# A change to a kernel

A Trainium2 kernel in raw Bass. Each change is traced through the code before it is run; then its result is given, and at the end why.

## The inputs

The reference program's inputs, by name, type and shape:

~~~text
L0_attn_x: float32 [16, 256, 128]
L0_attn_ln_g: float32 [128]
L0_attn_ln_b: float32 [128]
L0_attn_w_qkv: float32 [1024, 128]
L0_attn_w_out: float32 [128, 512]
L0_ffn_router_w: float32 [128, 8]
L0_ffn_router_b: float32 [8]
L0_ffn_sw1: float32 [128, 256]
L0_ffn_sb1: float32 [256]
L0_ffn_sw2: float32 [256, 128]
L0_ffn_sb2: float32 [128]
L0_ffn_rw1: float32 [8, 128, 256]
L0_ffn_rb1: float32 [8, 256]
L0_ffn_rw2: float32 [8, 256, 128]
L0_ffn_rb2: float32 [8, 128]
L1_attn_ln_w: float32 [128]
L1_attn_ln_b: float32 [128]
L1_attn_uv_w: float32 [640, 128]
L1_attn_uv_b: float32 [640]
L1_attn_gamma: float32 [2, 128]
L1_attn_beta: float32 [2, 128]
L1_attn_w: float32 [127]
L1_attn_o_w: float32 [128, 256]
L1_attn_o_b: float32 [128]
L1_ffn_gate_w: float32 [32, 128]
L1_ffn_gate_bias: float32 [32]
L1_ffn_expert_gate: float32 [32, 64, 128]
L1_ffn_expert_up: float32 [32, 64, 128]
L1_ffn_expert_down: float32 [32, 128, 64]
L1_ffn_shared_gate: float32 [128, 128]
L1_ffn_shared_up: float32 [128, 128]
L1_ffn_shared_down: float32 [128, 128]
~~~

## The kernel

This version passes the check below. Parts that the changes do not touch are left out, as marked.

~~~python
from contextlib import ExitStack
import numpy as np
import concourse.bass as bass
from concourse import mybir
F32 = mybir.dt.float32
F32R = mybir.dt.float32r
BF16 = mybir.dt.bfloat16
ALU = mybir.AluOpType
ACT = mybir.ActivationFunctionType
AX_X = mybir.AxisListType.X
P = 128
SEQS, SEQ, D = 16, 256, 128
G = 2
TOK = G * SEQ
TILES = TOK // P
STEPS = SEQS // G
LAST = STEPS - 1
HEADS, DH, WINDOW = 8, 64, 128
PAIRS = HEADS // 2
UNITS = PAIRS * G
E0, HID0 = 8, 256
# ... lines 22 to 24 left out
GE = 256
RING = 4
EPS = 1e-5
MASKED = -3.0e38
# ... lines 29 to 35 left out
class Event:
    def __init__(self, sem, per_step, unit=1):
        self.sem, self.per_step, self.unit = sem, per_step, unit
    @property
    def one(self):
        return self.sem, self.unit
    def at(self, s, i=None):
        done = s * self.per_step + (self.per_step if i is None else i + 1)
        return self.sem, done * self.unit
class Chain:
    def __init__(self, sem):
        self.sem, self.count = sem, 0
    def one(self):
        self.count += 1
        return self.sem, 1
    def last(self):
        return self.sem, self.count
class Waits:
    def __init__(self, engine):
        self.engine, self.met = engine, {}
    def wait_ge(self, sem, value):
        if value > self.met.get(sem, 0):
            self.met[sem] = value
            self.engine.wait_ge(sem, value)
def two_layers(nc, A, out):
    pe, act, dve, pool, sp = nc.tensor, nc.scalar, nc.vector, nc.gpsimd, nc.sync
    with ExitStack() as ctx:
        def sb(name, shape, dt=F32):
            return ctx.enter_context(nc.sbuf_tensor(name, shape, dt))
        def semaphore(name):
            return ctx.enter_context(nc.semaphore("s_" + name))
        def event(name, per_step=1, unit=1):
            return Event(semaphore(name), per_step, unit)
# ... lines 69 to 75 left out
        wide = sb("wide", [P, PAIRS, TOK])
# ... lines 77 to 94 left out
        wo1 = weight("wo1", [P, 2, D])
        sd = weight("sd", [P, P])
        ed = weight("ed", [P, CH1, D])
        relb = weight("relb", [P, 2, SEQ], bass.AP(tensor=A["wext"].tensor, offset=0,
                                                   ap=[[1, P], [P, 2], [1, SEQ]]))
        tri = weight("tri", [P, E0, E0], A["tri"].partition_broadcast(P))
        rw0 = sb("rw0", [P, 2, E0], F32R)
        wqk, wv = sb("wqk", [P, 2, HEADS * DH], F32R), sb("wv", [P, 2, HEADS * DH], F32R)
        uvw = sb("uvw", [P, 2, 5 * P], F32R)
        sgu = sb("sgu", [P, 2, 2, P], F32R)
        eg = sb("eg", [P, 2, CH1, P], F32R)
        eu = sb("eu", [P, 2, CH1, P], F32R)
        ident = sb("ident", [P, P])
        short_ident = sb("short_ident", [P, P], BF16)
        mask = sb("mask", [P, 2, P], BF16)
        half_power = sb("half_power", [P, 2, TILES])
        x1 = sb("x1", [P, TILES, D])
        x1s = sb("x1s", [P, TILES, D])
        y1r = sb("y1r", [P, TILES, D])
        y0r = sb("y0r", [P, TILES, D])
        stats = sb("stats", [P, 2, TILES, 6])
        mv = sb("mv", [P, 2, TILES, 2])
        ve = sb("ve", [P, 2, 2, TILES])
        rstd = sb("rstd", [P, 2, 2, TILES])
        shift = sb("shift", [P, 2, 2, TILES])
        yc = [sb("yc0", [P, 2, TOK], F32R), sb("yc1", [P, 2, TOK], F32R)]
        zc = sb("zc", [P, 2, TOK], F32R)
        lg0 = sb("lg0", [P, TILES, E0])
# ... lines 123 to 132 left out
        qr = sb("qr", [P, PAIRS, TOK])
        kr = sb("kr", [P, PAIRS, TOK])
        vr = sb("vr", [P, TILES, HEADS, DH])
        nmax = sb("nmax", [P, 3, 4])
        pw = sb("pw", [P, 2, 4, SEQ])
# ... lines 138 to 142 left out
        hid = pw[:, :, :, :].rearrange("p r (a b) k -> p (r a) (b k)", b=2)
# ... lines 144 to 169 left out
        kk = [(pw[:, 0, :, :] if s else qks[:, :, :].rearrange("p a (b k) -> p (a b) k", k=SEQ)).rearrange(
            "p (g j) k -> p g j k", g=G) for s in range(STEPS)]
        qa1, qs1 = qka, qks
        vrow = [rtmp[:, g, :].rearrange("p (b e) -> p b e", e=GE) for g in range(G)]
        gu = sb("gu", [P, 2, TOK])
        y1f = [pw[:, 1, 2:4, :].rearrange("p a k -> p (a k)") if s else gu[:, 0, :] for s in range(STEPS)]
# ... lines 176 to 179 left out
        ps = ctx.enter_context(nc.psum_tensor("ps", [P, 8, 512], F32))
# ... lines 181 to 183 left out
        def bank(k):
            return ps[:, k, :]
        SCORE_RING = (2, 3, 4, 5, 6)
        VALUE_BANK = 1
        TURN_BANKS = (0, 7)
# ... lines 189 to 192 left out
        def score_bank(u, par):
            return SCORE_RING[(2 * u + par) % 5]
        def pt_of(u):
            return pt2 if u % 3 == 2 else pt[:, u % 3, :, :]
        def affine(s, i):
            return qa1[:, i, :] if s else bank((6, 2)[i])
        def columns0(s):
            return yc[0 if s == 0 else 1]
        def columns1(s):
            return yc[1 if s == LAST else 0]
        LOADED = {n: semaphore("w_" + n) for n in weights}
        X = [event("x_even", 1, 16), event("x_odd", 1, 16)]
        OUT = event("out", 1, 16)
        SCRATCH0, SCRATCH1, SCRATCH2 = (event(n, 1, 16) for n in ("scratch0", "scratch1", "scratch2"))
        DEN_WIDE = event("den_wide", 2, 16)
        WB = [semaphore(f"wb{k}") for k in range(RING)]
        STAGED = [semaphore(f"staged{k}") for k in range(2)]
        CONSTANTS, IDENT, SHORT_IDENT = event("constants"), event("ident"), event("short_ident")
        VARIANCE, RSTD = [event("variance0"), event("variance1")], [event("rstd0"), event("rstd1")]
        SHIFT = [event("shift0"), event("shift1")]
        Y0_ROWS, Z0_ROWS, Y1_ROWS, Z1_ROWS = (event(n) for n in ("y0_rows", "z0_rows", "y1_rows", "z1_rows"))
        Y0_TURNED, Z0_TURNED, Y1_TURNED, Z1_TURNED = (event(n) for n in (
            "y0_turned", "z0_turned", "y1_turned", "z1_turned"))
        Y0_HIGH, Y0_LOW, Y1_COLS, Y1_HIGH, Y1_LOW = (event(n) for n in (
            "y0_high", "y0_low", "y1_cols", "y1_high", "y1_low"))
        Z0_HIGH, Z0_COLS, Z0_LOW, Z1_HIGH, Z1_COLS, Z1_LOW = (event(n) for n in (
            "z0_high", "z0_cols", "z0_low", "z1_high", "z1_cols", "z1_low"))
        WQK_SPLIT, WV_SPLIT, UVW_SPLIT = event("wqk_split"), event("wv_split"), event("uvw_split")
        PROJECTED, SWAPPED, STRAIGHT, TURNED_K, TURNED_Q, ROPED_K, ROPED = (event(n, PAIRS) for n in (
            "projected", "swapped", "straight", "turned_k", "turned_q", "roped_k", "roped"))
        VALUES, VALUE_ROWS = event("values", TILES), event("value_rows", TILES)
        SCORES, MAXIMA, INVERTED, WEIGHED = (event(n, UNITS) for n in (
            "scores", "maxima", "inverted", "weighed"))
        OUT_COLS = event("out_cols", PAIRS)
        EXPS, TRANSPOSED, PT = (event(n, 2 * UNITS) for n in ("exps", "transposed", "pt"))
        DEN_TURNED, DEN_COPIED, NORMALISED = event("den_turned"), event("den_copied"), event("normalised", PAIRS)
        LOGITS0, LOGITS0_ROWS, LOGITS0_LESS, EXP0, WEIGHTS0, WEIGHTS0_TURNED, WT0 = (event(n) for n in (
            "logits0", "logits0_rows", "logits0_less", "exp0", "weights0", "weights0_turned", "wt0"))
        UP0, GELU, DOWN0 = (event(n, 2 * (E0 + 1)) for n in ("up0", "gelu", "down0"))
        WEIGHTED0, ADDED0 = event("weighted0", E0), event("added0", E0 - 2)
        ATTENTION_OUT, JOINED0 = event("attention_out"), event("joined0")
        LAY0, ROWS0, X1, X1S = event("lay0"), event("rows0"), event("x1"), event("x1s")
        LOGITS1, TANH1, WEIGHTS1, WEIGHTS1_TURNED, WT1 = (
            event(n) for n in ("logits1", "tanh1", "weights1", "weights1_turned", "wt1"))
        UV, UV_SILU, AFFINE, SWAPPED1, TURNED1, ROPED1 = (event(n, k) for n, k in (
            ("uv", 3), ("uv_silu", 3), ("affine", 2), ("swapped1", 2), ("turned1", 2), ("roped1", 2)))
        V1, V1_BIASED, V1_SILU, QK1, KERNEL1, KV1, GATED = (event(n, 2) for n in (
            "v1", "v1_biased", "v1_silu", "qk1", "kernel1", "kv1", "gated"))
        GATE, SILU, UP, HH_WEIGHED, DOWN = (event(n, CH1 + 1) for n in (
            "gate", "silu", "up", "hh_weighed", "down"))
        HH_POOL, HH_DVE = event("hh_pool", CH1 - 2), event("hh_dve", 2)
        GATED_OUT, LAY1, ROWS1, OUT_ROWS = event("gated_out"), event("lay1"), event("rows1"), event("out_rows")
        HIGH, LOW = event("high"), event("low", 13)
# ... lines 246 to 256 left out
        def seqs(ap):
            return ap.rearrange("p (g t) -> p g t", g=G)
        def table(rope, i):
            return spread(rope[:, i, :], [(0, G), (1, SEQ)])
        first_loads = ["cols", "wqk", "wv", "rope0", "rw0", "gw", "w1"]
        load_order = first_loads + [n for n in weights if n not in first_loads]
        def load(engine, name):
            t, src = weights[name]
            engine.dma_start(t[tuple(slice(None) for _ in t.shape)], src).then_inc(LOADED[name], 16)
        staged = [("sgu", 0)] + [(n, c) for n in ("eg", "eu") for c in range(0, CH1, 4)]
        SPLIT_RW0, SPLIT_W1, SPLIT_STAGED = 0, 1, 4
        def staging(n):
            name, c = staged[n]
            chunks = 2 if name == "sgu" else 4
            half = gu[:, n % 2, :].rearrange("p (c k) -> p c k", k=P)[:, 0:chunks, :]
            src = A["sgu"] if name == "sgu" else A[name][:, c:c + 4, :]
            parts = [sgu[:, part, :, :] if name == "sgu" else {"eg": eg, "eu": eu}[name][:, part, c:c + 4, :]
                     for part in range(2)]
            return half, src, parts
        def sp_program():
            w = Waits(sp)
            sp.dma_start(xin[:, 0, :, :], A["x"][0]).then_inc(*X[0].one)
            for n, name in enumerate(load_order):
# ... lines 280 to 282 left out
            def stage(n):
                if n >= 2:
                    w.wait_ge(*LOW.at(0, SPLIT_STAGED + n - 2))
                half, src, _ = staging(n)
                sp.dma_start(half, src).then_inc(STAGED[n % 2], 16)
# ... lines 288 to 312 left out
            def weights_layer1(s, n):
# ... lines 314 to 324 left out
                for par in range(2):
                    src = bass.AP(tensor=scratch1.tensor, offset=(4 * n + par) * TOK,
                                  ap=[[0, 64], [2 * TOK, 2], [1, TOK]])
                    sp.dma_start(wb[64 * par:64 * par + 64, 2 * k:2 * k + 2, :], src).then_inc(WB[k], 16)
            def denominators(s):
# ... lines 330 to 341 left out
                for par in range(2):
                    src = bass.AP(tensor=scratch2.tensor, offset=par * TOK,
                                  ap=[[0, 64], [2 * TOK, PAIRS], [1, TOK]])
                    sp.dma_start(wide[64 * par:64 * par + 64, :, :], src).then_inc(*DEN_WIDE.one)
# ... lines 346 to 380 left out
        def pe_program():
            w = Waits(pe)
            freed = {}
            def take(k):
                if k in freed:
                    w.wait_ge(*freed[k])
            def turn_rows(src, k, done, emptied):
                take(k)
                for t in range(TILES):
                    m = pe.transpose(bank(k)[:, t * P:(t + 1) * P], src[:, t, :], ident[:, :])
                m.then_inc(*done.one)
                freed[k] = emptied
# ... lines 393 to 408 left out
            def project(s, p, k):
                w.wait_ge(*WQK_SPLIT.at(0))
                w.wait_ge(*Z0_HIGH.at(s))
                take(k)
                for part in range(2):
                    pe.matmul(bank(k), wqk[:, part, p * P:(p + 1) * P], zc[:, 0, :], start=part == 0, stop=False)
                w.wait_ge(*Z0_LOW.at(s))
                pe.matmul(bank(k), wqk[:, 0, p * P:(p + 1) * P], zc[:, 1, :],
                          start=False, stop=True).then_inc(*PROJECTED.one)
                freed[k] = (ROPED if s else STRAIGHT).at(s, p)
            def values(s, t, k):
                w.wait_ge(*WV_SPLIT.at(0))
                take(k)
                for part in range(2):
                    pe.matmul(bank(k), zc[:, 0, t * P:(t + 1) * P], wv[:, part, :], start=part == 0, stop=False)
# ... lines 424 to 437 stand in the diff
                    for par, b in enumerate(banks):
                        rows = slice(64 * par, 64 * par + 64)
                        q0 = g * SEQ + qt * P
                        m = pe.matmul(ps[:, b, qt * SEQ:(qt + 1) * SEQ], qr[rows, p, q0:q0 + P],
                                      kr[rows, p, g * SEQ:(g + 1) * SEQ], start=False, stop=True,
                                      skip_group_check=True)
                m.then_inc(*SCORES.one)
                for par, b in enumerate(banks):
                    freed[b] = EXPS.at(s, 2 * u + par)
            def turn(s, u, par):
                k = TURN_BANKS[par]
                w.wait_ge(*EXPS.at(s, 2 * u + par))
                take(k)
                for j in range(4):
                    kt, qt = j // 2, j % 2
                    m = pe.transpose(bank(k)[:, j * P:(j + 1) * P],
# ... lines 454 to 459 stand in the diff
                w.wait_ge(*VALUE_ROWS.at(s, 2 * g + 1))
                if g == 0:
                    take(b)
                for kt in range(2):
                    for par in range(2):
                        m = pe.matmul(bank(b)[64 * par:64 * par + 64, g * SEQ:(g + 1) * SEQ],
                                      vr[:, 2 * g + kt, 2 * p + par, :],
                                      pt_of(u)[:, 4 * par + 2 * kt:4 * par + 2 * kt + 2, :].rearrange(
                                          "p q k -> p (q k)"), start=kt == 0, stop=kt == 1)
                m.then_inc(*WEIGHED.one)
                freed[b] = OUT_COLS.at(s, p)
            def weigh_pair(s, p):
                for g in range(G):
                    weigh(s, G * p + g)
            def turn_denominators(s, k):
                w.wait_ge(*INVERTED.at(s))
                take(k)
                for t in range(TILES):
                    m = pe.transpose(bank(k)[0:HEADS, t * P:(t + 1) * P], rden[:, t, :], ident[:, :])
                m.then_inc(*DEN_TURNED.one)
                freed[k] = DEN_COPIED.at(s)
            def logits0(s, k):
                w.wait_ge(*Y0_LOW.at(s))
                w.wait_ge(*LOW.at(0, SPLIT_RW0))
                take(k)
                for t in range(TILES):
                    c, rows = 2 * E0 * t, slice(t * P, (t + 1) * P)
                    pe.matmul(bank(k)[:, c:c + 2 * E0], columns0(s)[:, 0, rows],
                              rw0[:, :, :].rearrange("p a e -> p (a e)"), start=True, stop=False,
                              skip_group_check=True)
                    m = pe.matmul(bank(k)[:, c:c + E0], columns0(s)[:, 1, rows], rw0[:, 0, :],
                                  start=False, stop=True, skip_group_check=True)
                m.then_inc(*LOGITS0.one)
                freed[k] = LOGITS0_ROWS.at(s)
            def turn_weights0(s, k):
                w.wait_ge(*WEIGHTS0.at(s))
                take(k)
                for t in range(TILES):
                    m = pe.transpose(bank(k)[0:E0, t * P:(t + 1) * P], wr0[:, :, t], ident[:, :])
                m.then_inc(*WEIGHTS0_TURNED.one)
                freed[k] = WT0.at(s)
            def up0(s, e):
                for c in range(2):
                    up0_half(s, e, c)
            def up0_half(s, e, c):
                w.wait_ge(*LOW.at(0, SPLIT_W1 + 2))
                w.wait_ge(*Y0_LOW.at(s))
                n = 2 * place0(e) + c
                k = UPS0[n % 2]
                take(k)
                long_product(k, w1[:, 0, e, c * P:(c + 1) * P], w1[:, 1, e, c * P:(c + 1) * P],
                             columns0(s)).then_inc(*UP0.one)
                freed[k] = GELU.at(s, n)
            def down0(s, e):
                w.wait_ge(LOADED["w2"], 16)
                k = ACC if e == E0 else DOWNS0[e % 2]
                for c in range(2):
                    n = 2 * place0(e) + c
                    w.wait_ge(*GELU.at(s, n))
                    if c == 0:
                        take(k)
                    pe.matmul(bank(k), w2[:, e, c, :], hid[:, n % 4, :], start=c == 0,
                              stop=c == 1 and e < E0).then_inc(*DOWN0.one)
                freed[k] = JOINED0.at(s) if e == E0 else WEIGHTED0.at(s, e)
# ... lines 524 to 529 left out
            def rows0(s, k):
                w.wait_ge(*LAY0.at(s))
                take(k)
                for t in range(TILES):
                    m = pe.transpose(bank(k)[:, t * P:(t + 1) * P], lay[:, t * P:(t + 1) * P], ident[:, :])
                m.then_inc(*ROWS0.one)
                freed[k] = X1.at(s)
            def rows1(s, k):
                w.wait_ge(*LAY1.at(s))
                take(k)
                for t in range(TILES):
                    m = pe.transpose(bank(k)[:, t * P:(t + 1) * P], lay[:, t * P:(t + 1) * P], ident[:, :])
                m.then_inc(*ROWS1.one)
                freed[k] = OUT_ROWS.at(s)
            def logits1(s, k):
                w.wait_ge(LOADED["gw"], 16)
                w.wait_ge(*Y1_COLS.at(s))
                take(k)
# ... lines 548 to 551 left out
                freed[k] = TANH1.at(s)
            def turn_weights1(s, k):
                w.wait_ge(*WEIGHTS1.at(s))
                take(k)
                for t in range(TILES):
                    m = pe.transpose(bank(k)[0:E1, t * P:(t + 1) * P], wr1[:, t, :], ident[:, :])
                m.then_inc(*WEIGHTS1_TURNED.one)
                freed[k] = WT1.at(s)
            def uv(s, c, i, k):
                w.wait_ge(*UVW_SPLIT.at(0))
                w.wait_ge(*Z1_LOW.at(s))
                take(k)
                for part in range(2):
                    pe.matmul(bank(k), uvw[:, part, c * P:(c + 1) * P], zc[:, 0, :], start=part == 0, stop=False)
                pe.matmul(bank(k), uvw[:, 0, c * P:(c + 1) * P], zc[:, 1, :],
                          start=False, stop=True).then_inc(*UV.one)
                freed[k] = UV_SILU.at(s, i)
            def v1(s, h, k):
                take(k)
                for t in range(2):
                    tt = 2 * h + t
                    half, rows = bank(k)[:, t * GE:(t + 1) * GE], slice(tt * P, (tt + 1) * P)
                    pe.matmul(half, zc[:, 0, rows], uvw[:, 0, 3 * P:5 * P], start=True, stop=False)
                    pe.matmul(half, zc[:, 0, rows], uvw[:, 1, 3 * P:5 * P], start=False, stop=False)
                    m = pe.matmul(half, zc[:, 1, rows], uvw[:, 0, 3 * P:5 * P], start=False, stop=True)
                m.then_inc(*V1.one)
                freed[k] = V1_BIASED.at(s, h)
            def qk1(s, g, k):
                w.wait_ge(*ROPED1.at(s, 1))
                take(k)
# ... lines 582 to 586 left out
                freed[k] = KERNEL1.at(s, g)
            def kv1(s, g, k):
                w.wait_ge(*KERNEL1.at(s, g))
                w.wait_ge(*V1_SILU.at(s, 1))
                take(k)
# ... lines 592 to 597 left out
                freed[k] = GATED.at(s, g)
            def up1(s, c):
# ... lines 600 to 602 left out
                gate, upw = [[sgu[:, part, n, :] if c < 0 else m[:, part, c, :] for part in range(2)]
                             for n, m in enumerate((eg, eu))]
                take(bg)
                long_product(bg, *gate, columns1(s)).then_inc(*GATE.one)
                freed[bg] = SILU.at(s, c + 1)
                take(bu)
                long_product(bu, *upw, columns1(s)).then_inc(*UP.one)
                freed[bu] = HH_WEIGHED.at(s, c + 1)
            def down1(s, c):
# ... lines 612 to 614 left out
                if c < 0:
                    take(ACC)
                pe.matmul(bank(ACC), sd[:, :] if c < 0 else ed[:, c, :], hh[(c + 1) % len(hh)], start=c < 0,
                          stop=c == CH1 - 1).then_inc(*DOWN.one)
                freed[ACC] = LAY1.at(s)
            def gated_out(s):
                w.wait_ge(LOADED["wo1"], 16)
                w.wait_ge(*GATED.at(s, 1))
                for ec in range(2):
                    m = pe.matmul(bank(ACC), wo1[:, ec, :], gu[:, ec, :], start=False, stop=False)
                m.then_inc(*GATED_OUT.one)
            def attention(s):
                first, second = s == 0, s == 1
                if first:
# ... lines 629 to 650 stand in the diff
                    if u == 4 and second:
                        turn_z1(0, score_bank(4, 1))
                    if u == 5 and second:
                        uv(0, 2, 0, 3)
# ... lines 655 to 663 stand in the diff
                    uv(0, 1, 2, 0)
                    up0(s, E0)
                else:
                    up0_half(s, 0, 0)
                if s > 1:
                    weigh_pair(s, PAIRS - 1)
                else:
                    weigh(s, 7)
                turn_denominators(s, 6)
                if second:
                    up0_half(s, 0, 0)
                up0_half(s, 0, 1)
            def experts0(s):
# ... lines 677 to 716 left out
                if s == 0:
                    scores(n, 0)
                down0(s, 7)
                if s == 0:
                    scores(n, 1)
# ... lines 722 to 756 left out
            def experts1(s):
# ... lines 758 to 804 left out
                if more:
                    scores(n, 0)
# ... lines 807 to 810 left out
                if more:
                    scores(n, 1)
                down1(x, 15)
                if not more:
                    rows1(x, 1)
            w.wait_ge(*CONSTANTS.at(0))
            w.wait_ge(*SHORT_IDENT.at(0))
# ... lines 818 to 823 left out
            for t, k in enumerate((4, 5, 4, 5)):
# ... lines 825 to 843 left out
            rows1(LAST, 4)
        def act_program():
            w = Waits(act)
            for n, name in enumerate(load_order):
# ... lines 848 to 851 left out
            def affine_cols(k, g, b, high, done):
                w.wait_ge(LOADED["cols"], 16)
                for dst, e in ((zc[:, 0, :], high), (bank(k), done)):
                    act.activation(dst, bank(k), ACT.Identity, bias=cols[:, b:b + 1],
# ... lines 856 to 875 left out
            def value_rows(s, t, k):
                w.wait_ge(*VALUES.at(s, t))
                w.wait_ge(*WEIGHED.at(s - 1))
                copy(vr[:, t, :, 0:DH], bank(k).rearrange("p (h d) -> p h d", d=DH), VALUE_ROWS)
            def exps(s, u, par):
                w.wait_ge(*MAXIMA.at(s, u))
                w.wait_ge(*(INVERTED.at(s, u - 3) if u >= 3 else INVERTED.at(s - 1)))
                if u >= 2:
                    w.wait_ge(*TRANSPOSED.at(s, 2 * (u - 2) + par))
                elif s == 1:
                    w.wait_ge(*DOWN0.at(0))
                for qt in range(2):
                    j = 2 * par + qt
                    m = act.activation(
                        pw[:, u % 2, j, :], ps[:, score_bank(u, par), qt * SEQ:(qt + 1) * SEQ], ACT.Exp,
                        bias=nmax[:, u % 3, j:j + 1], scale=1.0, accum_out=den[:, u % 3, j:j + 1])
                m.then_inc(*EXPS.one)
            def pt_copy(s, u, par):
                w.wait_ge(*TRANSPOSED.at(s, 2 * u + par))
                act.activation(pt_of(u)[:, 4 * par:4 * par + 4, :].rearrange("p a q -> p (a q)"),
                               bank(TURN_BANKS[par]), ACT.Copy).then_inc(*PT.one)
            def out_cols(s, p):
                w.wait_ge(*WEIGHED.at(s, G * p + G - 1))
                if p == PAIRS - 1 and s > 1:
# ... lines 900 to 913 left out
            def gelu_half(s, e, c):
                n = 2 * place0(e) + c
                w.wait_ge(*UP0.at(s, n))
                if n < 4:
                    w.wait_ge(*TRANSPOSED.at(s, 2 * 6 + n))
# ... lines 919 to 923 left out
            def lay1(s):
                w.wait_ge(*DOWN.at(s))
                act.activation(lay[:, :], bank(ACC), ACT.Identity, bias=cols[:, C_OB:C_OB + 1],
                               scale=1.0).then_inc(*LAY1.one)
            def normalise(layer, twice, s, dst, src, done):
                w.wait_ge(*SHIFT[layer].at(s))
                for t in range(TILES):
                    m = act.activation(dst[:, t, :], src[:, t, :], ACT.Identity,
# ... lines 932 to 953 left out
            def uv_silu(s, c, i, dst, k):
# ... lines 955 to 957 left out
                elif s == 0:
                    w.wait_ge(*WEIGHED.at(1, 5))
                act.activation(dst, bank(k), ACT.Silu, bias=cols[:, C_UVB + c:C_UVB + c + 1],
                               scale=1.0).then_inc(*UV_SILU.one)
            def affine1(s):
# ... lines 963 to 967 left out
                for i in range(2):
                    act.activation(affine(s, i), bs[:, :], ACT.Identity, bias=cols[:, C_BETA + i:C_BETA + i + 1],
# ... lines 970 to 983 left out
            def attention(s):
                first, second = s == 0, s == 1
                if second:
                    exp0(s)
                if first or second:
                    exps(s, 0, 0)
                    exps(s, 0, 1)
                for u in range(1, UNITS):
                    if u == 3 and second:
                        out_cols(s, 0)
                    exps(s, u, 0)
                    if u == 3 and second:
                        pt_copy(s, 2, 0)
                        pt_copy(s, 2, 1)
                    elif u in (3, 5, 7) and s < 2:
                        out_cols(s, u // G - 1)
                    if u == 4 and first:
                        exp0(s)
                    if u == 6 and first:
                        wt0_copy(s, score_bank(5, 1))
                    if u == 5 and second:
                        z1_cols(0, score_bank(4, 1))
                    exps(s, u, 1)
                    if u in (3, 5) and s > 1:
                        out_cols(s, u // G - 1)
                    if u == 3 and second:
                        z1_rows(0)
                if second:
# ... lines 1012 to 1029 left out
                if second:
# ... lines 1031 to 1077 left out
            def experts1(s):
# ... lines 1079 to 1106 left out
                    y1_high(s)
                for c in range(10, 15):
                    silu(x, c)
                if not more:
                    wt1_copy(s, 6)
                silu(x, 15)
                if more:
                    y1_high(s)
                    exp0(n)
                    exps(n, 0, 0)
                    exps(n, 0, 1)
                lay1(x)
            w.wait_ge(*IDENT.at(0))
            act.activation(short_ident[:, :], ident[:, :], ACT.Identity).then_inc(*SHORT_IDENT.one)
            z0_rows(0)
            y0_rows(0)
            z0_cols(0, 6)
            y0_high(0, 7)
            for t, k in enumerate((4, 5, 4, 5)):
                value_rows(0, t, k)
            for s in range(STEPS):
                attention(s)
                if s == 1:
                    experts0_and_chain1(s)
                else:
                    experts0(s)
                if s:
# ... lines 1134 to 1137 left out
        def dve_program():
            w = Waits(dve)
            def own(instruction):
                instruction.then_inc(*DVE_OWN.one())
                w.wait_ge(*DVE_OWN.last())
            def variance(layer, src):
                for t in range(TILES):
                    m = dve.bn_stats(stats[:, layer, t, :], src[:, t, :])
                own(m)
                for t in range(TILES):
                    m = dve.bn_aggr(mv[:, layer, t, :], stats[:, layer, t, :])
                own(m)
# ... lines 1150 to 1174 left out
            def split_wqk():
                w.wait_ge(LOADED["wqk"], 16)
                own(dve.tensor_copy(wqk[:, 0, :], wqk_whole))
# ... lines 1178 to 1202 left out
            def maxima(s, u):
                first, second = score_bank(u, 0), score_bank(u, 1)
                w.wait_ge(*SCORES.at(s, u))
                w.wait_ge(*(EXPS.at(s, 2 * (u - 3) + 1) if u >= 3 else EXPS.at(s - 1)))
                parts = [(first, 0, 2)] if second == first + 1 else [(first, 0, 1), (second, 1, 1)]
                for b, i, n in parts:
                    m = dve.tensor_reduce(
                        nmax[:, u % 3, 2 * i:2 * i + 2 * n],
                        ps[:, b:b + n, :].rearrange("p b (q k) -> p (b q) k", k=SEQ), AX_X, ALU.max, negate=True)
                m.then_inc(*MAXIMA.one)
            def pt_copy(s, u, par):
                if s == 1 and u == 2:
                    return
                if s == 1 and u == 3:
                    w.wait_ge(*PT.at(s, 2 * 2 + 1))
                w.wait_ge(*TRANSPOSED.at(s, 2 * u + par))
                if u >= 3:
                    w.wait_ge(*WEIGHED.at(s, u - 3))
                elif s == 1:
                    w.wait_ge(*LAY0.at(0))
                dve.tensor_copy(pt_of(u)[:, 4 * par:4 * par + 4, :].rearrange("p a q -> p (a q)"),
                                bank(TURN_BANKS[par])).then_inc(*PT.one)
            def invert(s, u):
                p, g = u // G, u % G
                w.wait_ge(*EXPS.at(s, 2 * u + 1))
                if u == 0:
                    w.wait_ge(*DEN_TURNED.at(s - 1))
                dve.reciprocal(rden[:, 2 * g:2 * g + 2, 2 * p:2 * p + 2].rearrange("p q h -> p h q"),
                               den[:, u % 3, :].rearrange("p (h q) -> p h q", q=2)).then_inc(*INVERTED.one)
            def rank(gt, eq, rk, value, n):
                other = spread(value, [(n, TILES), (0, n), (1, n)])
                self_ = spread(value, [(n, TILES), (1, n), (0, n)])
                dve.tensor_tensor(gt[:, :, :, :], other, self_, ALU.is_gt)
                own(dve.tensor_tensor(eq[:, :, :, :], other, self_, ALU.is_equal))
                own(dve.tensor_tensor(eq[:, :, :, :], eq[:, :, :, :],
                                      spread(tri[:, :, :], [(0, TILES), (E0, n), (1, n)]), ALU.mult))
                own(dve.tensor_tensor(gt[:, :, :, :], gt[:, :, :, :], eq[:, :, :, :], ALU.add))
                own(dve.tensor_reduce(rk[:, :], gt[:, :, :, :].rearrange("p t e f -> p (t e) f"),
                                      AX_X, ALU.add))
            def route0_logits(s, k):
# ... lines 1243 to 1245 left out
                own(dve.tensor_tensor(lg0[:, :, :], parts[:, :, 0, :], spread(rb0[:, :], [(0, TILES), (1, E0)]),
# ... lines 1247 to 1249 left out
            def route0_top(s):
                for t in range(TILES):
                    m = dve.max(top0[:, t, :], lg0[:, t, :])
                own(m)
                own(dve.memset(top0[:, :, 2:8], NONE))
                for t in range(TILES):
                    m = dve.match_replace(mr0[:, t, :], top0[:, t, :], lg0[:, t, :], TAKEN)
                own(m)
# ... lines 1258 to 1260 left out
            def route0_weights(s):
                w.wait_ge(*EXP0.at(s))
                w.wait_ge(*SCRATCH0.at(s - 1))
                own(dve.tensor_reduce(sm0[:, :], pr0[:, :, :], AX_X, ALU.add))
                own(dve.reciprocal(mx0[:, :], sm0[:, :]))
                own(dve.tensor_tensor(pr0[:, :, :], pr0[:, :, :], spread(mx0[:, :], [(1, TILES), (0, E0)]),
# ... lines 1267 to 1270 left out
            def weigh0(s, e):
# ... lines 1272 to 1274 left out
                if e == 0:
                    w.wait_ge(*WEIGHED.at(s))
# ... lines 1277 to 1308 left out
            def route1_scores(s):
                w.wait_ge(LOADED["gb"], 16)
                w.wait_ge(*TANH1.at(s))
                own(dve.tensor_scalar(sc1[:, :, :].rearrange("p t e -> p (t e)"), er1[:, :], 0.5, 0.5,
                                      ALU.mult, ALU.add))
                own(dve.tensor_tensor(ch1[:, :, :], sc1[:, :, :], spread(gb[:, :], [(0, TILES), (1, E1)]),
                                      ALU.add))
            def route1_groups(s):
                for i in range(TILES * GROUPS):
                    m = dve.max(top[:, i, :], flat[:, i, :])
                own(m)
                own(dve.tensor_tensor(gs1[:, :, :].rearrange("p t g -> p (t g)"),
                                      top[:, :, 0], top[:, :, 1], ALU.add))
            def route1_mask(s):
                rank(gt1, eq1, rk1, gs1[:, :, :], GROUPS)
                own(dve.tensor_scalar(gm1[:, :], rk1[:, :], 2.0, None, ALU.is_lt))
                mk = mk1[:, :, :].rearrange("p t (g e) -> p (t g) e", g=GROUPS)
                own(dve.tensor_tensor(mk, flat, spread(gm1[:, :], [(1, TILES * GROUPS), (0, E1 // GROUPS)]),
                                      ALU.mult))
                own(dve.tensor_scalar(mk1[:, :, :], mk1[:, :, :], 0.0, None, ALU.add))
            def route1_top(s):
                for t in range(TILES):
                    m = dve.max(top[:, t, :], mk1[:, t, :])
                own(m)
                for t in range(TILES):
                    m = dve.match_replace(mr1[:, t, :], top[:, t, :], mk1[:, t, :], TAKEN)
                own(m)
            def route1_weights(s):
                own(dve.tensor_tensor(mr1[:, :, :], mr1[:, :, :], mk1[:, :, :], ALU.not_equal))
                own(dve.tensor_tensor(mr1[:, :, :], mr1[:, :, :], sc1[:, :, :], ALU.mult))
                own(dve.tensor_reduce(sm1[:, :], mr1[:, :, :], AX_X, ALU.add))
                own(dve.tensor_scalar(sm1[:, :], sm1[:, :], 1e-20, None, ALU.add))
                own(dve.reciprocal(sm1[:, :], sm1[:, :]))
# ... lines 1342 to 1354 left out
            def rope1_add(s, i):
                w.wait_ge(LOADED["rope1"], 16)
                own(dve.tensor_tensor(seqs(affine(s, i)), seqs(affine(s, i)), table(rope1, 0), ALU.mult))
# ... lines 1358 to 1362 left out
            def kernel1(s, g, k):
                w.wait_ge(LOADED["relb"], 16)
                w.wait_ge(*QK1.at(s, g))
                own(dve.scalar_tensor_tensor(
# ... lines 1367 to 1397 left out
                    dve.tensor_tensor(hh[h], hh[h], sgl[:, (c + 1) % 3, :], ALU.mult).then_inc(*HH_DVE.one)
            def split_high(high, whole):
                dve.tensor_copy(high, whole).then_inc(*HIGH.one)
            def attention(s):
                first, second = s == 0, s == 1
                if first:
                    maxima(s, 0)
                    maxima(s, 1)
                    route0_logits(0, 6)
                    rope_out(s, 1, 3)
                    rope_in(s, 3, 1)
                for u in range(UNITS):
                    pt_copy(s, u, 0)
                    if u == 0 and s > 1:
                        maxima(s, 2)
                    pt_copy(s, u, 1)
                    if u == 0 and second:
                        x1_rows(0, VALUE_BANK)
                    if u == 1 and s > 1:
                        out_rows(s - 2, 1)
                    if u and u < UNITS - 2 or u == 0 and s < 2:
                        maxima(s, u + 2)
                    invert(s, u)
                    if u == 1 and second:
                        variance1(0)
                    if u == 2 and second:
                        route0_weights(s)
                        shifts(1, 0)
                    if u == 1 and first:
                        route0_top(s)
                    if u == 2 and first:
                        route0_less(s)
                    if u == 4 and first:
                        route0_weights(s)
                    if u == 5 and first:
                        variance0(1)
                    if u == 4 and second:
                        z1_low(0, score_bank(4, 1))
                    if u == 6 and second:
                        v1_bias(0, 0, 5)
                if second:
                    v1_bias(0, 1, 2)
                    variance0(2)
                if first:
                    shifts(0, 1)
            def experts0(s):
                x, n, first, more = s - 1, s + 1, s == 0, s < LAST
# ... lines 1445 to 1468 left out
                if first:
# ... lines 1470 to 1472 left out
                if first:
# ... lines 1474 to 1477 left out
                if first:
# ... lines 1479 to 1481 left out
                if first:
# ... lines 1483 to 1577 left out
            dve.wait_ge(*CONSTANTS.at(0))
# ... lines 1579 to 1598 left out
            for c in range(-1, CH1):
                weighted(LAST, c)
            out_rows(LAST, 4)
        def pool_program():
            w = Waits(pool)
            def own(instruction):
                instruction.then_inc(*POOL_OWN.one())
                w.wait_ge(*POOL_OWN.last())
            def constants():
                own(pool.memset(ident[:, :], 0.0))
                pool.affine_select(out=ident[:, :], in_=ident[:, :], compare_op=ALU.not_equal, fill=1.0,
                                   base=0, pattern=[[-1, P]], channel_multiplier=1).then_inc(*IDENT.one)
                pool.memset(half_power[:, :, :], -0.5)
                own(pool.memset(mask[:, :, :], 0.0))
                for qt, sign in enumerate((1, -1)):
                    m = pool.affine_select(out=mask[:, qt, :], in_=mask[:, qt, :], compare_op=ALU.is_ge,
                                           fill=MASKED, base=0, pattern=[[-sign, P]],
                                           channel_multiplier=sign)
                m.then_inc(*CONSTANTS.one)
            def power(layer, s):
                w.wait_ge(*VARIANCE[layer].at(s))
                pool.tensor_tensor(rstd[:, layer, :, :], ve[:, layer, :, :], half_power[:, :, :],
                                   ALU.pow).then_inc(*RSTD[layer].one)
            def rope_turn(s, p):
                h = p % 2
                w.wait_ge(LOADED["rope0"], 16)
                w.wait_ge(*SWAPPED.at(s, p))
                w.wait_ge(*SCORES.at(s - 1))
                pool.tensor_tensor(seqs(kr[:, p, :]), seqs(qks[:, h, :]), table(rope0, 1),
                                   ALU.mult).then_inc(*TURNED_K.one)
                pool.tensor_tensor(seqs(qr[:, p, :]), seqs(qks[:, h, :]), table(rope0, 3),
                                   ALU.mult).then_inc(*TURNED_Q.one)
# ... lines 1631 to 1664 left out
            def split(high, low, whole):
                own(pool.tensor_copy(high, whole))
                split_low(low, whole, high)
            def split_wv():
                w.wait_ge(LOADED["wv"], 16)
                own(pool.tensor_copy(wv[:, 0, :], wv_whole))
                pool.tensor_tensor(wv[:, 1, :], wv_whole, wv[:, 0, :].bitcast(F32),
                                   ALU.subtract).then_inc(*WV_SPLIT.one)
            def split_uvw():
                w.wait_ge(LOADED["uvw"], 16)
                own(pool.tensor_copy(uvw[:, 0, :], uvw_whole))
                pool.tensor_tensor(uvw[:, 1, :], uvw_whole, uvw[:, 0, :].bitcast(F32),
                                   ALU.subtract).then_inc(*UVW_SPLIT.one)
            def split_w1(i):
                w.wait_ge(LOADED["w1"], 16)
                rows = slice(3 * i, 3 * i + 3)
                split(w1[:, 0, rows, :], w1[:, 1, rows, :], w1_whole[:, rows, :])
            def split_staged(n):
                w.wait_ge(STAGED[n % 2], 16 * (n // 2 + 1))
                half, _, parts = staging(n)
                split(*parts, half)
# ... lines 1686 to 1768 left out
            def experts1(s):
# ... lines 1770 to 1773 left out
                    gate_hidden(x, c)
                if s + 2 < STEPS:
                    power(0, s + 2)
                gate_hidden(x, 6)
                rope1_turn(s, 0)
                gate_hidden(x, 7)
                rope1_turn(s, 1)
                for c in range(8, CH1 - 2):
                    gate_hidden(x, c)
                if s < LAST:
                    shortcut(s)
            constants()
            power(0, 0)
            split_wv()
            rope_turn(0, 0)
            rope_turn(0, 1)
            w.wait_ge(*HIGH.at(0))
            split_low(rw0[:, 1, :], rw0_whole[:, :], rw0[:, 0, :])
            for s in range(STEPS):
                attention(s)
                if s == 1:
                    experts0_and_chain1(s)
                else:
                    experts0(s)
# ... lines 1798 to 1807 left out
def shape_constants():
    f4 = np.float32
    half = np.arange(0, DH, 2).astype(np.float64)
    inv = (1.0 / 10000.0 ** (half / DH)).astype(f4).astype(np.float64)
    base = (half + 0.4 * DH) / (1.4 * DH)
    tok = np.arange(SEQ, dtype=np.float64)
    rope0 = np.zeros((P, 4, SEQ), f4)
    for part, (shift, sign, gain) in enumerate(((WINDOW, -1.0, 1.0), (2 * WINDOW, 1.0, DH ** -0.5))):
        pos = tok + shift - WINDOW
        ang = np.outer(inv, pos)
        sc = base[:, None] ** (sign * (pos - 3 * WINDOW // 2) / (WINDOW // 2)) * gain
        for head in range(2):
            rows = slice(64 * head, 64 * head + 64)
            rope0[rows, 2 * part, :] = np.repeat(np.cos(ang) * sc, 2, axis=0)
            s = np.repeat(np.sin(ang) * sc, 2, axis=0)
            s[0::2] *= -1.0
            rope0[rows, 2 * part + 1, :] = s
# ... lines 1825 to 1833 left out
def lay_out(i):
    def t(a):
        return np.asarray(a)
    rows = lambda a: t(a).reshape(STEPS, TILES, P, D).transpose(0, 2, 1, 3)
# ... lines 1838 to 1851 left out
    two = lambda a: t(a).reshape(CH1, 2 * HID1, D).transpose(2, 0, 1)
    return {
        "x": rows(i["L0_attn_x"]),
# ... lines 1855 to 1888 left out
~~~

## The check

Each version is built for the chip and then run in the instruction-level simulator with its race detector on. The run must end, and the outputs must be finite and agree with the reference within bounds. A version can fail by a data race, a semaphore race, a deadlock, NaN or inf, wrong values, a read of memory that it has not written, or a refusal by the build. The simulator fills memory that was never written with NaN and refuses most reads of bytes that still belong to an earlier tile. The race detector takes semaphore waits and drains, with what follows from them, as order. Queue order serves between TensorE's matmuls and transposes, except in the row-tile case below; on another engine it does not order a compute instruction's write after an earlier compute instruction's read, whatever the distance. It also counts as data races, when nothing orders them, two engines on one PSUM bank and 32-partition quadrant, reads included; two matmuls from different row tiles of one tiling mode into one bank and quadrant; and two Pool instructions in which different Q7 cores both read or both write the same 16 partitions, the cores being counted from each operand's start partition. A wait on an engine's compute instruction covers its earlier compute instructions. Most reads of SBUF or PSUM bytes last written under another tensor's name are refused, padding included.

## Change 1, to the kernel above

~~~diff
--- before.py
+++ after.py
@@ -424,14 +424,19 @@
                 pe.matmul(bank(k), zc[:, 1, t * P:(t + 1) * P], wv[:, 0, :],
                           start=False, stop=True).then_inc(*VALUES.one)
                 freed[k] = VALUE_ROWS.at(s, t)
+            def half_rows(h):
+                return slice(64 * h, 64 * h + 64)
             def scores(s, u):
                 p, g = u // G, u % G
                 banks = [score_bank(u, par) for par in range(2)]
                 for b in banks:
                     take(b)
-                    pe.matmul(ps[:, b, P:3 * P], short_ident[:, :],
-                              mask[:, :, :].rearrange("p q k -> p (q k)"), start=True, stop=False,
-                              skip_group_check=True)
+                for h in range(2):
+                    for par, b in enumerate(banks):
+                        rows = half_rows((par + h) % 2)
+                        pe.matmul(ps[:, b, P:3 * P], short_ident[rows, :],
+                                  mask[rows, :, :].rearrange("p q k -> p (q k)"), start=h == 0, stop=False,
+                                  skip_group_check=True)
                 w.wait_ge(*ROPED_K.at(s, p))
                 w.wait_ge(*ROPED.at(s, p))
                 for qt in range(2):
@@ -454,6 +459,22 @@
                                      pw[:, u % 2, 2 * par + qt, kt * P:(kt + 1) * P], ident[:, :])
                 m.then_inc(*TRANSPOSED.one)
                 freed[k] = PT.at(s, 2 * u + par)
+            def turn_by_halves(s, u):
+                for par, k in enumerate(TURN_BANKS):
+                    w.wait_ge(*EXPS.at(s, 2 * u + par))
+                    take(k)
+                for h in range(2):
+                    for j in range(4):
+                        kt, qt = j // 2, j % 2
+                        for par, k in enumerate(TURN_BANKS):
+                            half = (par + h) % 2
+                            rows, c = half_rows(half), j * P + 64 * half
+                            m = pe.transpose(bank(k)[:, c:c + 64],
+                                             pw[rows, u % 2, 2 * par + qt, kt * P:(kt + 1) * P],
+                                             ident[rows, rows])
+                m.then_inc(TRANSPOSED.sem, 2)
+                for par, k in enumerate(TURN_BANKS):
+                    freed[k] = PT.at(s, 2 * u + par)
             def weigh(s, u):
                 p, g, b = u // G, u % G, VALUE_BANK
                 w.wait_ge(*PT.at(s, 2 * u + 1))
@@ -629,22 +650,34 @@
                     scores(s, 0)
                     logits0(0, 6)
                     scores(s, 1)
-                for u in range(UNITS):
+                if s > 1:
+                    turn(s, 0, 0)
+                    turn(s, 0, 1)
+                    rows1(s - 2, 1)
+                    scores(s, 2)
+                    for u in range(1, UNITS - 1):
+                        if u > 1 and u % G == 1:
+                            weigh_pair(s, u // G - 1)
+                        if u < 3:
+                            scores(s, u + 2)
+                        turn_by_halves(s, u)
+                        if 2 < u < UNITS - 2:
+                            scores(s, u + 2)
+                    up0_half(s, E0, 0)
+                    weigh_pair(s, PAIRS - 2)
+                    turn(s, 7, 0)
+                    turn(s, 7, 1)
+                    up0_half(s, E0, 1)
+                for u in range(UNITS if s < 2 else 0):
                     if u > 1 and second:
                         weigh(s, u - 1)
-                    if s > 1 and u > 1 and u % G == 1:
-                        weigh_pair(s, u // G - 1)
                     turn(s, u, 0)
                     if u and first or u == 1 and second:
                         weigh(s, u - 1)
                     if u == 0 and second:
                         rows0(0, VALUE_BANK)
-                    if u < 3 and s > 1:
-                        scores(s, u + 2)
                     turn(s, u, 1)
-                    if u == 0 and s > 1:
-                        rows1(s - 2, 1)
-                    if u < UNITS - 2 and (u > 2 or s < 2):
+                    if u < UNITS - 2:
                         scores(s, u + 2)
                     if u == 5 and first:
                         turn_weights0(s, score_bank(5, 1))
@@ -655,9 +688,9 @@
                     if u == 6 and second:
                         uv(0, 0, 1, 4)
                         v1(0, 0, 5)
-                    if u == 6 and not second:
+                    if u == 6 and first:
                         up0_half(s, E0, 0)
-                    if u == 7 and not second:
+                    if u == 7 and first:
                         up0_half(s, E0, 1)
                 if second:
                     v1(0, 1, 2)
~~~

### Trace

1. The diff, hunk by hunk.
- Hunk 1: adds `half_rows`; in `scores` both `take(b)` come first, then the mask seed becomes four K=64 matmuls over `short_ident[rows, :]` and `mask[rows, :, :]` into `ps[:, b, P:3 * P]` of the two score banks, with `start=h == 0`.
- Hunk 2: adds `turn_by_halves`: waits on `EXPS` and `freed` for banks 0 and 7, then 16 transposes of 64-partition pieces of `pw`, and one increment of `TRANSPOSED` by 2.
- Hunk 3: for s > 1, a new TensorE order of `turn`, `rows1`, `scores`, `weigh_pair`, `turn_by_halves` and `up0_half`; the old loop runs only for s < 2.
- Hunk 4: the `up0_half(s, E0, ...)` calls in the loop are limited to `first`.

2. Hunk 1, values. The seed is identity^T @ mask, so rows 0:64 of the operands give output partitions 0:64 the mask and zeros elsewhere, and rows 64:128 do the converse. The sum of h = 0 and h = 1 is the mask; MASKED meets only 0. Output is [128, 256], K = 64, both operands start on the same partition, 0 or 64, in bf16. The h = 0 matmul has `start=True` and covers all four quadrants, so it clears the bank's bits and sets columns 128:384, where h = 1 adds. `short_ident` and `mask` are written before `w.wait_ge(*SHORT_IDENT.at(0))` and `CONSTANTS.at(0)`. The numbers hold.

3. Hunk 1, first trip: `scores(0, 0)`, banks `SCORE_RING[0]` = 2 and `SCORE_RING[1]` = 3. Issue order:
- M1: h=0, par=0, bank 2, rows 0:64.
- M2: h=0, par=1, bank 3, rows 64:128.
- M3: h=1, par=0, bank 2, rows 64:128.
- M4: h=1, par=1, bank 3, rows 0:64.
All four have K = 64 and M = 128, one tiling mode. M1 and M3 write bank 2, columns 128:384, all four quadrants, from row tiles 0 and 64. M2 and M4 do likewise in bank 3.

4. Does anything order M3 after M1? M1 carries no `then_inc`. Between M1 and M3 stands only M2, with no `wait_ge` and no drain. Both `take(b)` precede M1; the waits on `ROPED_K` and `ROPED` follow M4. Only queue order is left, and the check excludes it across row tiles. The Trainium skill, page "PSUM — Partial Sum Buffer", states that different row tiles may not access one bank at the same time, that software must synchronise them, and that such a pair raises a collision. M2 in between is neither a wait nor a drain. M1 and M3 form an unordered pair in one bank and quadrant.

5. Is this new? Before the change each bank got one seed with all 128 rows, a different tiling mode from the K=64 score matmuls, and afterwards only one row tile: `rows = slice(64 * par, ...)` with bank `banks[par]`. Bank 2 saw only rows 0:64 in the 64-row mode. Now it sees rows 0:64 (M1), 64:128 (M3), then 0:64 again (scores). The M3-to-score pair is separated by `ROPED_K.at(s, p)` and `ROPED.at(s, p)`, whose producers do not wait on M3 in the printed lines; for u = 1 both waits are dropped by `Waits`, since p = 0 is already met. That is a second pair of the same kind. It recurs on every trip: u = 4 uses banks 5 and 6, u = 7 uses banks 6 and 2.

6. Hunk 2, values and operands. A transpose of `pw[rows, ..., kt*P:(kt+1)*P]`, [64 queries, 128 keys], gives [128, 64] at columns `j*P + 64*half`, which is where queries 64*half onward lay in the whole transpose. `ident[rows, rows]` is a 64×64 identity starting on the same partition as the data. All is fp32. Each column range is written once: for bank 0, h=0 fills 0:64, 128:192, 256:320, 384:448 and h=1 the rest. The layout for `pt_copy` is kept.

7. Hunk 2, ordering. First trip is s = 2, u = 1. Bank 0 takes four transposes from rows 0:64, then four from rows 64:128; bank 7 the reverse. No wait lies inside the loops. The last bank-0 write of h=0 (columns 384:448) and the first of h=1 (columns 64:128) are different row tiles in one bank and all quadrants; disjoint columns do not matter to the rule. This is the fault of step 4 again, met later.

8. Hunk 2, counts. `TRANSPOSED` has 16 per step. For s > 1: `turn` twice (2), six calls by 2 (12), `turn` twice (2), total 16. At s = 2, u = 1 the value jumps from 34 to 36; `pt_copy(2, 1, 0)` waits for 32+3 = 35 and `pt_copy(2, 1, 1)` for 36. Value 35 is never held, but only the one increment can pass it. Whether the detector objects to a jumped value the Trainium skill does not say; it would come at s = 2.

9. Hunk 3, deadlock at s > 1? `turn_by_halves(s, u)` now needs `EXPS` 2u+1 before `TRANSPOSED` 2u rises.
- `exps(s, u, 1)` needs `MAXIMA(u)`, `INVERTED(u-3)`, `TRANSPOSED(2(u-2)+1)`. VectorE issues `maxima(s, u)` in trip u-2, after `pt_copy(s, u-2, 1)`; `scores(s, u)` was issued earlier. These are met.
- u = 1: `scores(s, 3)` takes banks 3 and 4, freed by `EXPS` 1 and 2, which need no later TensorE work.
- u = 2: `scores(s, 4)` takes banks 5 and 6, freed by `EXPS` 3 and 4; `MAXIMA(2)` is issued in trip 0.
- u = 3: `weigh_pair(s, 0)` needs `PT` up to index 3 and bank 1 from `OUT_ROWS.at(s-2)`; `out_rows` follows `pt_copy(s, 1, 1)`. `out_cols(s, 0)` follows `exps(s, 3, 1)` and waits on `WEIGHED` 1, issued already.
- After the loop: `up0_half(s, E0, 0)`, `weigh_pair(s, 2)` needing `PT` 11, then `turn(s, 7, ·)`, as in the old order for u = 6 and 7. `UPS0` and `place0` are left out.
`turn(s, 0, 1)` and `rows1` now precede `scores(s, 2)`; `turn(s, 0, 1)` needs `EXPS` 1, issued in `experts1` of the previous step. No cycle appears.

10. Removed and moved blocks. Each call carries its own waits inside its function, so none is lost. `scores` runs for u = 2..7 at s > 1 (2; 3, 4; 5, 6, 7), `weigh_pair` for p = 0, 1, 2, and p = 3 later. Hunk 4: `not second` covered s = 0 and s > 1; s = 0 keeps the calls in the loop and s > 1 has them in its branch, so `UP0` still gets its count.

11. Weighing. Values, shapes, counts and waits close. The row-tile pairs do not: M1 and M3 in bank 2 are unordered on every schedule, and they occur in the very first `scores(0, 0)`. The seed-to-score pair and the halved transposes at s = 2 follow, and the jumped `TRANSPOSED` value is only a possible later objection. The forecast is a data race reported as a PSUM bank conflict between row tiles in `scores`.

Verdict before the run: it fails with a data race (chance of passing: 12 in 100).

### Result

The version failed with a data race.

~~~text
PsumBankConflict: PSUM bank conflict (core 0): PE WRITE(ps) and the earlier PE WRITE(ps) both use PSUM bank 2, partitions 0-31, and nothing orders them: the earlier instruction is PE instruction #33 and engine PE is only synchronized with PE instructions through #26. PSUM collision: two Tensor Engine matmuls from different row tiles (stationary operands at SBUF partitions 0 and 64, tiling mode 64x128) write the same PSUM bank quadrant (partitions 0-127 and 0-127) without ordering. The PE array runs different row tiles of one tiling mode concurrently; on trn2 this is NRT error 1004 (PSUM_COLLISION) at 4 or more fp32 columns per matmul and silently wrong sums at 1-2 columns.
Prior Instruction I-6230 :  PE Matmult wait:S[s_straight]>=2 out=[dt.float32@ps_set+1152:[[4096, 128], [1, 256]]] in=[dt.bfloat16@mask_set:[[256, 64], [1, 256]], dt.bfloat16@short_ident_set:[[128, 64], [1, 128]]] start_tensor_calc=True stop_tensor_calc=False tile_size=(64, 128) tile_position=(0, 0) 
Current Instruction I-6232 :  PE Matmult out=[dt.float32@ps_set+1152:[[4096, 128], [1, 256]]] in=[dt.bfloat16@mask_set+16384:[[256, 64], [1, 256]], dt.bfloat16@short_ident_set+8192:[[128, 64], [1, 128]]] start_tensor_calc=False stop_tensor_calc=False tile_size=(64, 128) tile_position=(64, 0) 
~~~

## Trying a fix

Step 4 found it: I-6230, tile_position (0, 0), is M1, and I-6232, at (64, 0), is M3. Both write bank 2 at 1152 = 2 * 512 + 128; M1 is #33, synchronisation reaches #26. Own-semaphore waits can separate the halves, also in step 7.

~~~diff
--- before.py
+++ after.py
@@ -244,4 +244,5 @@
         GATED_OUT, LAY1, ROWS1, OUT_ROWS = event("gated_out"), event("lay1"), event("rows1"), event("out_rows")
         HIGH, LOW = event("high"), event("low", 13)
+        ROW_TILES = Chain(semaphore("row_tiles"))
         DVE_OWN, POOL_OWN = Chain(semaphore("dve_own")), Chain(semaphore("pool_own"))
         def wb_layer0(k, s):
@@ -427,4 +428,7 @@
             def half_rows(h):
                 return slice(64 * h, 64 * h + 64)
+            def finish_half(instruction):
+                instruction.then_inc(*ROW_TILES.one())
+                w.wait_ge(*ROW_TILES.last())
             def scores(s, u):
                 p, g = u // G, u % G
@@ -434,8 +438,10 @@
                 for h in range(2):
                     for par, b in enumerate(banks):
-                        rows = half_rows((par + h) % 2)
-                        pe.matmul(ps[:, b, P:3 * P], short_ident[rows, :],
-                                  mask[rows, :, :].rearrange("p q k -> p (q k)"), start=h == 0, stop=False,
-                                  skip_group_check=True)
+                        rows = half_rows((par + h + 1) % 2)
+                        m = pe.matmul(ps[:, b, P:3 * P], short_ident[rows, :],
+                                      mask[rows, :, :].rearrange("p q k -> p (q k)"), start=h == 0, stop=False,
+                                      skip_group_check=True)
+                    if h == 0:
+                        finish_half(m)
                 w.wait_ge(*ROPED_K.at(s, p))
                 w.wait_ge(*ROPED.at(s, p))
@@ -473,4 +479,6 @@
                                              pw[rows, u % 2, 2 * par + qt, kt * P:(kt + 1) * P],
                                              ident[rows, rows])
+                    if h == 0:
+                        finish_half(m)
                 m.then_inc(TRANSPOSED.sem, 2)
                 for par, k in enumerate(TURN_BANKS):
~~~

One wait after each first half covers both banks' earlier writes. Swapping the seed halves makes each bank's second seed use the row tile of its scores, so queue order serves there. The awaited instruction is always already issued, so no deadlock arises. Risks are one more semaphore, left-out neighbours of these banks, and the kept increment of TRANSPOSED by 2, which first runs at s = 2. They look smaller than the repair is sound. Chance of passing: 83 in 100.

The patched version passed the check.

The pass confirms that the unordered row tiles were the fault, and that the kept increment of `TRANSPOSED` by 2 is accepted; the patched version was not run on a chip. The patch cures the fault: each bank keeps both halves. It gives up the overlap between halves, across both banks, so M3 also waits for M2. Step 5's pair is closed by the swap to `(par + h + 1) % 2`. No hunk was tested alone.

## Why change 1 failed

The rule is in the Trainium skill, page "PSUM — Partial Sum Buffer": row tiles of one tiling mode must not write one bank and quadrant unordered, and software has to supply that order. A chip is harmed: it raises error 1004 from 4 fp32 columns upward, and each seed writes 256. Before the change the seed used all 128 rows, another tiling mode, and each use of a bank then saw one row tile.

The trace in hindsight. Steps 3 and 4 decided it. One clause of step 9 is false: it places `maxima(s, u)` after `pt_copy(s, u-2, 1)`, but for s > 1 VectorE issues `maxima(s, 2)` between `pt_copy(s, 0, 0)` and `pt_copy(s, 0, 1)`. Step 5's sentence that bank 2 saw only rows 0:64 in the 64-row mode holds for u = 0 and u = 5 alone: at u = 2 and u = 7 bank 2 belongs to par = 1, whose scores use rows 64:128. Neither slip bore on the result. The further pairs of steps 5 and 7 were not run to a message of their own; the patched version orders both. The doubt of step 8 is settled for the check: the patched version keeps `m.then_inc(TRANSPOSED.sem, 2)` and the waits of `pt_copy` for 35 and 36, and it passed. Step 9 rested on left-out lines, `UPS0` and `place0` among them; the pass bears out its finding of no deadlock. Step 3 took `scores(0, 0)` as the first trip; the message gives no u, but bank 2 at par = 0 fits u = 0.

To carry over. When a K=128 matmul or transpose is split into 64-row tiles, list for each PSUM bank the start partitions of the operands that write it. Two row tiles of one tiling mode in one bank and quadrant need a semaphore wait or a drain between them, or else separate banks or quadrants, or one row tile for both; interleaving with another bank's matmul is not order.
